# A change to a kernel

A Trainium2 kernel in raw Bass. Each change is traced through the code before it is run; then its result is given, and at the end why.

## The inputs

From the reference program:

~~~python
kernel_name = 'mk_cond_resid_d4_seqx_r4_a94a6c'
~~~

The reference program's inputs, by name, type and shape:

~~~text
x: float32 [4, 512, 256]
cond_8: float32 [4, 8]
L0_cond_skill_gate: float32 [8, 256, 1024]
L0_cond_skill_up: float32 [8, 256, 1024]
L0_cond_skill_down: float32 [8, 1024, 256]
L0_cond_shared_gate: float32 [256, 1024]
L0_cond_shared_up: float32 [256, 1024]
L0_cond_shared_down: float32 [1024, 256]
L1_cond_W_up: float32 [8, 512, 256]
L1_cond_b_up: float32 [8, 512]
L1_cond_W_gate: float32 [8, 512, 256]
L1_cond_b_gate: float32 [8, 512]
L1_cond_W_down: float32 [8, 256, 512]
L1_cond_b_down: float32 [8, 256]
L2_cond_weight: float32 [8, 256, 256]
L2_cond_mask: float32 [256, 256]
L2_cond_bias: float32 [256]
L3_cond_W_base: float32 [256, 256]
L3_cond_b_base: float32 [256]
L3_cond_As: float32 [8, 16, 256]
L3_cond_Bs: float32 [8, 256, 16]
~~~

## The kernel

This version passes the check below. Parts that the changes do not touch are left out, as marked.

~~~python
import numpy as np
import concourse.bass as bass
from concourse import mybir
from contextlib import ExitStack
F32 = mybir.dt.float32
F32R = mybir.dt.float32r
I32 = mybir.dt.int32
U32 = mybir.dt.uint32
ALU = mybir.AluOpType
ACT = mybir.ActivationFunctionType
AX = mybir.AxisListType
P = 128
B, S, D = 4, 512, 256
# ... lines 14 to 17 left out
KD = D // P
NQ = S // P
MLP_CHUNKS = I0 // P
C1 = H1 // P
RAW_SLOTS = 3
W_SLOTS = 4
KIND = 2 * 3
# ... lines 25 to 27 left out
HALF = S // 2
PAIRED = {0: 0, 2: 6}
JOINT = 2
SHARED = 2
OWN = (SHARED + 2 * MLP_CHUNKS, SHARED + 2 * MLP_CHUNKS, 2 * MLP_CHUNKS, 2 * MLP_CHUNKS)
# ... lines 33 to 37 left out
PRODUCTS, COPIES, SUMS, PARTS = 7, 3, 4, 3
# ... lines 39 to 61 left out
CA_HI_AT = {7: 0, 15: 1}
# ... lines 63 to 125 left out
def raw_slot(j):
    return (j - 1) % RAW_SLOTS
def raw_landed(j):
    return 64 * ((j - 1) // RAW_SLOTS + (raw_slot(j) > 0))
SLOTS = [[i % 4 if i < UNIT_AT[0] else i % 2 for i in range(OWN[0])],
# ... lines 131 to 135 left out
    earlier = [(b2, i2) for b2, i2 in IN_ORDER[:IN_ORDER.index((b, i))] if SLOTS[b2][i2] == SLOTS[b][i]]
    return earlier[-1] if earlier else None
X_LAST = 4 * JOINT + KD
def build(nc, t):
    ctx = ExitStack()
    with ctx:
        def sb(name, shape, dt=F32):
            return ctx.enter_context(nc.sbuf_tensor(name, shape, dt))
        def sem(name):
            return ctx.enter_context(nc.semaphore(name))
        raw = sb("raw", [P, RAW_SLOTS, KIND, 2 * P])
        w_hi = sb("w_hi", [P, W_SLOTS, KIND, P], F32R)
        w_lo = sb("w_lo", [P, W_SLOTS, KIND, P], F32R)
        res_hi = sb("res_hi", [P, 2, KIND, P], F32R)
        res_lo = sb("res_lo", [P, 2, KIND, P], F32R)
        early = sb("early", [P, B * NQ * D])
        x_nat = early[:, :].rearrange("p (b q d) -> p b q d", b=B, q=NQ)
        w2_raw = early[:, :].rearrange("p (g k d) -> p g (k d)", g=E, k=KD)
        x_hi = sb("x_hi", [P, KD, B * S], F32R)
        x_lo = sb("x_lo", [P, KD, B * S], F32R)
# ... lines 156 to 208 left out
        ident = sb("ident", [P, P])
# ... lines 210 to 237 left out
        bank_a = [ctx.enter_context(nc.psum_tensor(f"bank_a{n}", [P, S], F32)) for n in range(2)]
        bank_b = [ctx.enter_context(nc.psum_tensor(f"bank_b{n}", [P, S], F32)) for n in range(2)]
        out0 = ctx.enter_context(nc.psum_tensor("out0", [P, KD, S], F32))
        tail = ctx.enter_context(nc.psum_tensor("tail", [P, KD, S], F32))
# ... lines 242 to 244 left out
        first_down_in = [sem(f"first_down_in{c}") for c in range(2)]
        x0_in = [sem(f"x0_in{k}") for k in range(KD)]
# ... lines 247 to 276 left out
        a_ready = sem("a_ready")
        b_ready = sem("b_ready")
# ... lines 279 to 287 left out
        tail_free = sem("tail_free")
# ... lines 289 to 291 left out
        x_hi_ready = sem("x_hi_ready")
# ... lines 293 to 300 left out
        weights_lo = sem("weights_lo")
        bias1_staged = sem("bias1_staged")
        mine_staged = sem("mine_staged")
        out_ready = sem("out_ready")
        warm_ready = sem("warm_ready")
        x0_turned = sem("x0_turned")
        x0_copied = sem("x0_copied")
# ... lines 308 to 314 stand in the diff
        bank0_done = sem("bank0_done")
        end_down = sem("end_down")
        end_hi = sem("end_hi")
        end_f = sem("end_f")
        end_lo = sem("end_lo")
        end_rows = sem("end_rows")
        t_step = sem("t_step")
# ... lines 322 to 335 left out
        xs_last = early[:, 0:KD * S].rearrange("p (k s) -> p k s", k=KD)
        out_last = early[:, KD * S:KD * S + NQ * D].rearrange("p (q d) -> p q d", q=NQ)
        xs_last_hi = w_hi[:, 0:2, :, :].rearrange("p s n m -> p (s n m)")[:, 0:KD * S].rearrange("p (k s) -> p k s", k=KD)
        xs_last_lo = w_lo[:, 0:2, :, :].rearrange("p s n m -> p (s n m)")[:, 0:KD * S].rearrange("p (k s) -> p k s", k=KD)
        ca_last_hi = w_hi[:, 0:2, :, :].rearrange("p s n m -> p (s n m)")[:, KD * S:KD * S + KD * D]
        ca_last_lo = w_lo[:, 0:2, :, :].rearrange("p s n m -> p (s n m)")[:, KD * S:KD * S + KD * D]
        def w1_chunk(b, c):
            if b <= JOINT:
                return tuple(w[:, c].rearrange("p n m -> p (n m)") for w in (w1_hi, w1_lo))
            return tuple(x[:, c // 2, (c % 2) * KIND * P:(c % 2 + 1) * KIND * P] for x in (x_hi, x_lo))
        sums_of = lambda b: tail if b % 2 else out0
        spare_of = lambda b: out0 if b % 2 else tail
        bank_x, bank_y = ({b: banks[pair_tile(b)] for b in PAIRED} for banks in (bank_a, bank_b))
# ... lines 349 to 355 left out
        out_pair = out_sb[:, :, :].rearrange("p (k q) d -> p k (q d)", k=KD)
        t_tiles = {0: (out_pair[:, 0], sums_flat, xs[:, 0], out_pair[:, 1]),
                   2: (out_pair[:, 0], sums_flat, c3[:, :], out_pair[:, 1])}
        def main_blocks(m):
            return slice(16 * (m % 2), 16 * (m % 2) + 4)
        def sum_blocks(m):
            return slice(16 * (m % 2) + 4, 16 * (m % 2) + 8)
        def down_blocks(b, m):
            place = 8 + 2 * ((m + (0 if b else 1)) % 3)
            return slice(place, place + 2)
        def combined(b, x, n):
            start = (n // 2 + (0 if b else JOINT)) * S
            return x[:, n % 2, start:start + S]
# ... lines 369 to 374 stand in the diff
            return arg_l[b:b + 1, n:n + 1].bitcast(I32)
        def opcode_index(b):
            return arg_l[b:b + 1, 0:1].bitcast(I32)
        weight_slots = [(res_hi, res_lo, 0), (res_hi, res_lo, 1), (w_hi, w_lo, 2), (w_hi, w_lo, 3), (w_hi, w_lo, 0), (w_hi, w_lo, 1)]
        def split_slots(b, i):
            hi, lo, n = weight_slots[SLOTS[b][i]]
            return hi[:, n], lo[:, n]
        def own_raw(b, i):
            j = piece_of("own", b, i)
            return raw[:, raw_slot(j), :, (i % 2) * P:(i % 2 + 1) * P]
        def pair_raw(b, m):
            c = FIRST_JOINT[b] + m
            j = piece_of("joint", b, c)
            return raw[:, raw_slot(j), :, (c % 2) * P:(c % 2 + 1) * P], raw_in[raw_slot(j)], raw_landed(j)
        @block.sync
        def _(sp):
            def load_piece(j, gate, up, down):
                slot, (kind, b, c) = raw_slot(j), PIECE_ORDER[j]
                if j >= RAW_SLOTS:
                    kind2, b2, c2 = PIECE_ORDER[j - RAW_SLOTS]
                    if kind2 == "own":
                        sp.wait_ge(split_lo, splits_done(b2, c2 + 1) + (j == RAW_SLOTS))
                    else:
                        sp.wait_ge(pair_w_lo, PARTS * (PAIRED[b2] + c2 + 1 - FIRST_JOINT[b2]) + 2)
                m = c if kind == "joint" or (b < JOINT and c < SHARED) else (c - (SHARED if b < JOINT else 0)) % MLP_CHUNKS
                cols = slice(m * P, (m + 2) * P)
                if j == 1:
                    return load_by_chunk(slot, m, gate, up, down)
                for n, w in ((0, gate), (2, up)):
                    sp.dma_start(raw[:, slot, n:n + 2, :],
                                 w.rearrange("(k p) i -> p k i", p=P)[:, :, cols]).then_inc(raw_in[slot], 16)
                for half_n in range(2):
                    sp.dma_start(raw[:, slot, 4:6, half_n * P:(half_n + 1) * P],
                                 down[(m + half_n) * P:(m + half_n + 1) * P, :]
                                 .rearrange("p (j d) -> p j d", j=KD)).then_inc(raw_in[slot], 16)
            def load_by_chunk(slot, m, gate, up, down):
                for c in range(2):
                    place, rows = slice(c * P, (c + 1) * P), slice((m + c) * P, (m + c + 1) * P)
                    for n, w in ((0, gate), (2, up)):
                        sp.dma_start(raw[:, slot, n:n + 2, place],
                                     w.rearrange("(k p) i -> p k i", p=P)[:, :, rows]).then_inc(skill_in[c], 16)
                    sp.dma_start(raw[:, slot, 4:6, place], down[rows, :].rearrange("p (j d) -> p j d", j=KD)).then_inc(skill_in[c], 16)
            shared = [t["L0_cond_shared_" + n] for n in ("gate", "up", "down")]
            skill = [t["L0_cond_skill_" + n] for n in ("gate", "up", "down")]
            def skill_rows(b, n):
                e = sp.value_load(skill_index(b, n), min_val=0, max_val=E - 1)
                return [w[bass.ds(e, 1)].rearrange("a r c -> (a r) c") for w in skill]
            def load_l1(e, raw1, name):
                w = t["L1_cond_" + name][bass.ds(e, 1)].rearrange("a (n j) (k q i) -> q j (a k) n i", j=32, q=4, i=32)
                for q in range(4):
                    sp.dma_start(raw1[32 * q:32 * (q + 1)].rearrange("j k (n i) -> j k n i", i=32), w[q])\
                        .then_inc(w1_in, 16)
            l1_weights = ((raw_gate1, "W_gate"), (raw_down1, "W_down"), (raw_up1, "W_up"))
            x_rows = t["x"].rearrange("b (q p) d -> b p q d", q=NQ)
            def load_x(b):
                blocks = t["x"][b].rearrange("(n j) (k q i) -> q j k n i", j=32, q=4, i=32)
# ... lines 431 to 442 stand in the diff
            def first_l1(n):
                sp.wait_ge(*((l3_turn, 2), (l3_lo, 1))[n % 2])
                load_l1(sp.value_load(opcode_index(0), min_val=0, max_val=E - 1), *l1_weights[n])
            def later_l1(b):
                sp.wait_ge(turn_f, 3 * C1 * b)
                e = sp.value_load(opcode_index(b), min_val=0, max_val=E - 1)
                for turned_x, (raw1, name) in enumerate(l1_weights[1:] + l1_weights[:1], start=1):
                    if b == 1 and turned_x > 1:
                        sp.wait_ge(x_turn, turned_x)
                    load_l1(e, raw1, name)
            sp.wait_ge(route_step, 2)
            for j, (kind, b, c) in enumerate(PIECE_ORDER):
# ... lines 455 to 457 left out
                if kind == "own" and own_skill >= 0 and own_skill % MLP_CHUNKS == 0:
                    rows = skill_rows(b, own_skill // MLP_CHUNKS)
                load_piece(j, *(rows if kind == "own" and own_skill >= 0 else shared))
# ... lines 461 to 468 left out
                if (kind, b, c) == ("own", 1, 6):
                    sp.wait_ge(turn_f, 3 * C1)
# ... lines 471 to 474 left out
            def store_tiles(b, place, tiles, rows_ready):
                sp.wait_ge(out_ready, rows_ready)
                sp.dma_start(t["out"][b].rearrange("(q p) d -> p q d", q=NQ)[:, tiles], place[:, tiles]).then_inc(last_stored, 16)
            store_tiles(JOINT, out_sb, slice(0, 2), 2 * JOINT + 1)
# ... lines 479 to 481 left out
            sp.wait_ge(last_stored, 96)
        @block.gpsimd
        def _(pool):
            nc.gpsimd.memset(ident[:, :], 0.0).then_inc(const_pool, 1)
# ... lines 486 to 489 left out
            def share(ins):
                share_steps[0] += 1
                ins.then_inc(share_step, 1)
# ... lines 493 to 506 left out
            for q in range(4):
                rows = slice(32 * q, 32 * (q + 1))
# ... lines 509 to 526 left out
            pool.wait_ge(x0_turned, KD)
# ... lines 528 to 539 left out
            def store(b):
                pool.wait_ge(out_ready, 2 * (b + 1))
                pool.dma_start(t["out"][b].rearrange("(q p) d -> p q d", q=NQ), out_sb[:, :, :]).then_inc(rows_moved, 16)
# ... lines 543 to 567 left out
        def _(act):
            def split(b, i):
# ... lines 570 to 572 left out
                else:
                    act.wait_ge(raw_in[raw_slot(j)], raw_landed(j))
# ... lines 575 to 589 left out
                nc.scalar.activation(split_slots(b, i)[0], own_raw(b, i), ACT.Copy).then_inc(split_hi, 1)
            def units_before(b):
                return sum(n for b2, n in UNITS.items() if b2 < b)
            def activate(b, n, func, bias=None):
                g = hiddens_before(b) + n
                act.wait_ge(a_ready, g + 1)
# ... lines 596 to 599 left out
                nc.scalar.activation(hid[:, tile_of(g)], bank_a[tile_of(g)][:, :], func, **kw).then_inc(act_ready, 1)
            def hidden_hi(b, n):
# ... lines 602 to 606 left out
                nc.scalar.activation(hid_hi[:, tile_of(g)], hid[:, tile_of(g)], ACT.Copy).then_inc(hid_hi_ready, 1)
            def l3_operand_hi():
                act.wait_ge(l3_in, 48)
                nc.scalar.activation(a3_hi[:, :], a3, ACT.Copy).then_inc(l3_hi, 1)
                act.wait_ge(l3_f, 1)
                for b in range(B):
                    nc.scalar.activation(b3_y_hi[:, b * D:(b + 1) * D], b3_t[:, :], ACT.Copy, scale=y_lora[:, b:b + 1]).then_inc(l3_hi, 1)
            def later_x_hi(b):
# ... lines 615 to 617 left out
                nc.scalar.activation(x_hi[:, :, b * S:(b + 1) * S], x_turned[b].rearrange("p (k s) -> p k s", k=KD), ACT.Copy)\
                    .then_inc(x_hi_ready, 1)
            def turn_chunk_hi(b, c):
                act.wait_ge(turn_f, 3 * (C1 * b + c + 1))
                nc.scalar.activation(w1_chunk(b, c)[0], turned_w, ACT.Copy).then_inc(turn_hi, 1)
# ... lines 623 to 633 left out
            def combined_hi(b, which):
                steps = 4 * (b // JOINT)
                for n, step in which:
                    act.wait_ge(t_step, steps + step)
                    nc.scalar.activation(combined(b, x_hi, n), t_tiles[b][n], ACT.Copy).then_inc(t_hi, 1)
# ... lines 639 to 646 left out
            def pair_down_hi(b, m):
                blocks, _, _ = pair_raw(b, m)
                wait(act, pair_down, 2 * (PAIRED[b] + m - 2))
                nc.scalar.activation(w_hi_blocks[:, down_blocks(b, m)], blocks[:, 4:6], ACT.Copy).then_inc(pair_w_hi, 1)
            def pair_gates_hi(b, m):
# ... lines 652 to 660 left out
                nc.scalar.activation(w_hi_blocks[:, main_blocks(m)], blocks[:, 0:4], ACT.Copy).then_inc(pair_w_hi, 1)
            def pair_sums_hi(b, m):
                act.wait_ge(pair_w_sum, SUMS * (PAIRED[b] + m + 1))
                nc.scalar.activation(w_hi_blocks[:, sum_blocks(m)], sums[:, :, :], ACT.Copy).then_inc(pair_w_hi, 1)
            def pair_hidden_hi(b, m, n):
# ... lines 666 to 670 left out
                full, hi, _ = pair_tiles[b][n]
                nc.scalar.activation(hi, full, ACT.Copy).then_inc(pair_hid_hi, 1)
            def pair_unit(b, m):
# ... lines 674 to 682 left out
                nc.scalar.activation(first_copy[b], bank_x[b][:, :], ACT.Copy).then_inc(pair_copy, 1)
# ... lines 684 to 699 left out
                nc.scalar.activation(low_sum, bank_x[b][:, :], ACT.Copy).then_inc(pair_copy, 1)
# ... lines 701 to 704 left out
                nc.scalar.activation(high_sum, bank_y[b][:, :], ACT.Copy).then_inc(pair_copy, 1)
# ... lines 706 to 720 left out
            def weights_split_hi(hi, whole, ready):
                act.wait_ge(*ready)
                nc.scalar.activation(hi[:, :], whole, ACT.Copy).then_inc(weights_hi, 1)
            def residual_hi(b, stage):
                if b - 1 in PAIRED and stage == 0:
                    act.wait_ge(pair_down, 2 * units_before(b))
                for k in range(KD):
                    act.wait_ge(xs_ready, 4 * (b - 1) + 2 * stage + k + 1)
                    nc.scalar.activation(xs_hi[:, k], xs[:, k], ACT.Copy).then_inc(xs_hi_ready, 1)
            def closing():
# ... lines 731 to 733 left out
                for m in range(2 * C1):
                    activate(b, OWN[b] + m, ACT.Silu, (bias1, bias1_last)[m // C1][:, m % C1:m % C1 + 1])
                    hidden_hi(b, OWN[b] + m)
                    if m == 0:
                        for k in range(KD):
                            act.wait_ge(xs_ready, X_LAST + k + 1)
                            nc.scalar.activation(xs_last_hi[:, k], xs_last[:, k], ACT.Copy).then_inc(xs_hi_ready, 1)
                    if m == C1:
                        for k in range(KD):
                            act.wait_ge(xs_ready, X_LAST + KD + k + 1)
                            nc.scalar.activation(xs_hi[:, k], xs[:, k], ACT.Copy).then_inc(xs_hi_ready, 1)
                for n in range(2 * KD):
                    k, h = n // 2, n % 2
                    act.wait_ge(end_f, n + 1)
                    nc.scalar.activation(xs_last_hi[:, k, h * HALF:(h + 1) * HALF], xs_last[:, k, h * HALF:(h + 1) * HALF],
                                         ACT.Copy).then_inc(end_hi, 1)
                for q in (1, 3):
                    act.wait_ge(out_ready, 2 * JOINT + 4 + q)
                    act.dma_start(t["out"][b].rearrange("(q p) d -> p q d", q=NQ)[:, q:q + 1], out_last[:, q:q + 1])\
                       .then_inc(last_stored, 16)
            def first_head():
                for i in range(UNIT_AT[0]):
                    activate(0, i, ACT.Gelu_apprx_tanh)
                    if i == 0:
                        hidden_hi(0, i)
                    if i + SPLIT_AHEAD <= UNIT_AT[0]:
                        split(0, i + SPLIT_AHEAD)
                    if i:
# ... lines 762 to 768 stand in the diff
                        l3_operand_hi()
                    if i in T_HI_AT:
                        combined_hi(0, T_HI_AT[i])
                    if i == MAIN_AT:
                        pair_main_hi(0, 0)
                    if i == SUMS_AT[0] + 1:
# ... lines 775 to 777 left out
            def second():
                b = 1
                for i in range(OWN[b]):
# ... lines 781 to 799 left out
                    if i in CA_HI_AT:
                        done = CA_HI_AT[i]
                        weights_split_hi(ca_hi, out0[:, 1, :], (tail_ready, tails_before(done) + product_of(done, "ca")))
# ... lines 803 to 828 left out
            def pair_rest():
                b = JOINT + 1
                for i in range(OWN[b]):
# ... lines 832 to 840 left out
                        residual_hi(b, 0)
                    if i == C_PLACE[b] + 1:
                        weights_split_hi(c3_hi, c3[:, :], (weights_f, b + 1))
                    if i == A_REST_SPLIT:
                        weights_split_hi(a2_hi, a2[:, :], (a2_step, A_STEPS * (b + 1)))
                    if i in REST_LO_AT:
                        turn_chunk_hi(b, REST_LO_AT[i])
# ... lines 848 to 866 stand in the diff
            for m in range(UNITS[0]):
                pair_unit(0, m)
            second()
            pair_head()
            for m in range(UNITS[JOINT]):
                pair_unit(JOINT, m)
# ... lines 873 to 875 left out
        def _(dve):
            def split(b, i):
                dve.wait_ge(split_hi, highs_done(b, i))
                hi, lo = split_slots(b, i)
                nc.vector.tensor_tensor(lo, own_raw(b, i), hi.bitcast(F32), ALU.subtract).then_inc(split_lo, 1)
            def hidden(b, n, weight=None, bias=None):
                g = hiddens_before(b) + n
                dve.wait_ge(act_ready, g + 1)
                dve.wait_ge(b_ready, g + 1)
                tile, bank = hid[:, tile_of(g)], bank_b[tile_of(g)][:, :]
                if bias is not None:
                    ins = nc.vector.scalar_tensor_tensor(tile, bank, bias, tile, ALU.add, ALU.mult)
                elif weight is not None:
                    ins = nc.vector.scalar_tensor_tensor(tile, bank, weight, tile, ALU.mult, ALU.mult)
                else:
                    ins = nc.vector.tensor_tensor(tile, bank, tile, ALU.mult)
                ins.then_inc(hid_ready, 1)
            def hidden_lo(b, n):
                tile = tile_of(hiddens_before(b) + n)
                dve.wait_ge(hid_hi_ready, hiddens_before(b) + n + 1)
                nc.vector.tensor_tensor(hid_lo[:, tile], hid[:, tile], hid_hi[:, tile].bitcast(F32),
                                        ALU.subtract).then_inc(hid_lo_ready, 1)
# ... lines 898 to 906 left out
            def turn_chunk_lo(b, c):
                dve.wait_ge(turn_f, 3 * (C1 * b + c + 1))
                dve.wait_ge(turn_hi, C1 * b + c + 1)
                hi, lo = w1_chunk(b, c)
                nc.vector.tensor_tensor(lo, turned_w, hi.bitcast(F32), ALU.subtract).then_inc(turn_lo, 1)
# ... lines 912 to 937 left out
            def a2_step_n(b, n):
                wait(dve, a2_step, b * A_STEPS + n)
                if n == 0:
                    dve.wait_ge(w2_in, 48)
                    dve.wait_ge(picks_in, 16)
                    ins = nc.vector.tensor_scalar(a2[:, :], w2_raw[:, 0, :], picks[:, b, 2:3], None, ALU.mult)
                elif n < E:
                    ins = nc.vector.scalar_tensor_tensor(a2[:, :], w2_raw[:, n, :], picks[:, b, 2 + n:3 + n], a2[:, :],
                                                         ALU.mult, ALU.add)
                elif n == E:
                    ins = nc.vector.tensor_tensor(a2[:, :], a2[:, :], mask_nat[:, :], ALU.mult)
                else:
                    for k in range(KD):
                        block_k = a2[:, k * D + k * P:k * D + (k + 1) * P]
                        ins = nc.vector.tensor_tensor(block_k, block_k, ident[:, :], ALU.add)
                        if k == 0:
                            ins.then_inc(a2_step, 1)
                ins.then_inc(a2_step, 1)
# ... lines 956 to 959 left out
            def weights_split_lo(b, n, hi, lo, whole):
                dve.wait_ge(weights_hi, 3 * b + n)
                nc.vector.tensor_tensor(lo[:, :], whole, hi[:, :].bitcast(F32), ALU.subtract).then_inc(weights_lo, 1)
# ... lines 963 to 967 left out
            def x_sum(b):
                for k in range(KD):
                    cols = batch_cols(b)
                    nc.vector.tensor_tensor((xs if b <= JOINT else xs_last)[:, k], x_lo[:, k, cols].bitcast(F32),
                                            x_hi[:, k, cols].bitcast(F32), ALU.add).then_inc(xsum_ready, 1)
# ... lines 973 to 995 left out
            def closing():
                b = B - 1
                rows_done = tails_before(b) + product_of(b, "out")
                for m in range(2 * C1):
# ... lines 1000 to 1004 left out
                    if m == 0:
                        dve.wait_ge(xsum_ready, KD * B)
                        for k, done in enumerate(((bank0_done, 1), (down_done, hiddens_before(B)))):
                            dve.wait_ge(*done)
                            nc.vector.tensor_tensor(xs_last[:, k], tail[:, k, :], xs_last[:, k], ALU.add).then_inc(xs_ready, 1)
# ... lines 1010 to 1030 left out
                for h in range(2):
                    for k in range(KD):
                        dve.wait_ge(end_hi, 2 * k + h + 1)
                        nc.vector.tensor_tensor(half(xs_last_lo, k, h), half(xs_last, k, h), half(xs_last_hi, k, h).bitcast(F32),
                                                ALU.subtract).then_inc(end_lo, 1)
# ... lines 1036 to 1041 left out
            def closing_lo(n, lo, full, hi):
                for k in range(KD):
                    dve.wait_ge(xs_hi_ready, X_LAST + n + k + 1)
                    nc.vector.tensor_tensor(lo[:, k], full[:, k], hi[:, k].bitcast(F32), ALU.subtract).then_inc(xs_lo_ready, 1)
# ... lines 1046 to 1048 left out
            def chain(ins):
                steps[0] += 1
                ins.then_inc(prep_step, 1)
# ... lines 1052 to 1055 left out
            def later_x_lo(b):
                dve.wait_ge(x_turn, b)
                dve.wait_ge(x_hi_ready, KD + b)
                cols = slice(b * S, (b + 1) * S)
                nc.vector.tensor_tensor(x_lo[:, :, cols], x_turned[b].rearrange("p (k s) -> p k s", k=KD),
                                        x_hi[:, :, cols].bitcast(F32), ALU.subtract).then_inc(x_lo_ready, 1)
# ... lines 1062 to 1097 left out
            def l3_operand_lo():
# ... lines 1099 to 1101 left out
                for b in range(B):
                    cols = slice(b * D, (b + 1) * D)
# ... lines 1104 to 1229 left out
            def beside_l1(c):
# ... lines 1231 to 1237 left out
                elif c == 1:
                    dve.wait_ge(t_step, 7)
                    nc.vector.tensor_tensor(out_pair[:, 0], out_pair[:, 0], c3[:, :], ALU.subtract).then_inc(t_step, 1)
                    nc.vector.tensor_tensor(c3[:, :], sums_flat, c3[:, :], ALU.subtract).then_inc(t_step, 1)
# ... lines 1242 to 1259 left out
            def pair_sums(b, m):
                blocks, landed, count = pair_raw(b, m)
                done = SUMS * (PAIRED[b] + m)
# ... lines 1263 to 1268 left out
                dve.wait_ge(pair_w_sum, done + 1)
                nc.vector.tensor_tensor(sums[:, 1], sums[:, 0], blocks[:, 0], ALU.add).then_inc(pair_w_sum, 1)
                dve.wait_ge(pair_w_sum, done + 3)
                nc.vector.tensor_tensor(sums[:, 3], sums[:, 1], blocks[:, 1], ALU.add).then_inc(pair_w_sum, 1)
            def pair_main_lo(b, m, which=(0, 1)):
                blocks, _, _ = pair_raw(b, m)
                for n in which:
                    part, place = ((blocks[:, 0:4], main_blocks(m)), (blocks[:, 4:6], down_blocks(b, m)))[n]
# ... lines 1277 to 1279 left out
            def pair_sums_lo(b, m):
                dve.wait_ge(pair_w_hi, PARTS * (PAIRED[b] + m + 1))
                nc.vector.tensor_tensor(w_lo_blocks[:, sum_blocks(m)], sums[:, :, :], w_hi_blocks[:, sum_blocks(m)].bitcast(F32),
                                        ALU.subtract).then_inc(pair_w_lo, 1)
            def pair_hidden_lo(b, m, n):
                dve.wait_ge(pair_hid_hi, 2 * (PAIRED[b] + m) + n + 1)
                full, hi, lo = pair_tiles[b][n]
                nc.vector.tensor_tensor(lo, full, hi.bitcast(F32), ALU.subtract).then_inc(pair_hid_lo, 1)
# ... lines 1288 to 1407 left out
            nc.vector.memset(filler.bitcast(F32), 1.0).then_inc(warm_ready, 1)
            nc.vector.memset(ones[:, :], 1.0).then_inc(const_dve, 1)
            def first_down_parts(c):
                part = raw[:, raw_slot(0), 4:6, c * P:(c + 1) * P]
                dve.wait_ge(first_down_in[c], 16)
                nc.vector.tensor_copy(res_hi[:, c, 4:6], part).then_inc(first_down_hi, 1)
# ... lines 1414 to 1436 stand in the diff
                .then_inc(second_lo, 1)
            first_head()
            for m in range(UNITS[0]):
                pair_unit(0, m)
            second()
            pair_head()
# ... lines 1443 to 1447 left out
        def _(pe):
# ... lines 1449 to 1456 left out
            def gate_or_up(b, pair, half, weights, v_hi, v_lo):
                (hi, lo), n = weights, 2 * half
                bank = (bank_a, bank_b)[half][tile_of(hiddens_before(b) + pair)]
                for k in range(KD):
                    ins = product(bank[:, :], hi[:, n + k], lo[:, n + k], v_hi(k), v_lo(k), k == 0, k == KD - 1)
                ins.then_inc((a_ready, b_ready)[half], 1)
            def down(b, n, weights, banks, start, stop):
                hi, lo = weights
                tile = tile_of(hiddens_before(b) + n)
                pe.wait_ge(hid_hi_ready, hiddens_before(b) + n + 1)
                for j in range(KD):
                    nc.tensor.matmul(banks[:, j, :], hi[:, 4 + j], hid_hi[:, tile], start=start, stop=False)
                    nc.tensor.matmul(banks[:, j, :], lo[:, 4 + j], hid_hi[:, tile], start=False, stop=False)
                pe.wait_ge(hid_lo_ready, hiddens_before(b) + n + 1)
                for j in range(KD):
                    ins = nc.tensor.matmul(banks[:, j, :], hi[:, 4 + j], hid_lo[:, tile], start=False, stop=stop)
                ins.then_inc(down_done, 1)
            def wait_pair_free(b, pair):
# ... lines 1475 to 1495 stand in the diff
                if (b, i) == (0, 2):
                    pe.wait_ge(split_lo, splits_done(0, 1))
                elif b or i >= 2:
                    pe.wait_ge(split_lo, splits_done(b, i))
                else:
                    pe.wait_ge(second_lo, 1)
                gate_up(b, hidden_of(b, i), split_slots(b, i),
                        lambda k: x_hi[:, k, batch_cols(b)], lambda k: x_lo[:, k, batch_cols(b)])
            def l0_down(b, i):
# ... lines 1505 to 1510 left out
                down(b, hidden_of(b, i), split_slots(b, i), sums_of(b), i == 0 and b in PAIRED, False)
            def last_down(b):
                down(b, -1, split_slots(b - 1, OWN[b - 1] - 1), tail, False, True)
            def last_down_banks():
                hi, lo = split_slots(B - 1, OWN[B - 1] - 1)
                tile = tile_of(hiddens_before(B) - 1)
                pe.wait_ge(hid_lo_ready, hiddens_before(B))
                for j, done in ((0, bank0_done), (1, down_done)):
                    product(tail[:, j, :], hi[:, 4 + j], lo[:, 4 + j], hid_hi[:, tile], hid_lo[:, tile], False, True)\
                        .then_inc(done, 1)
# ... lines 1521 to 1529 left out
            def c_product(b):
                if b == 0:
                    pe.wait_ge(tail_free, 1)
# ... lines 1533 to 1537 left out
                for k in range(KD):
                    rows, cols = slice(k * P, (k + 1) * P), bass.ds(b * D, D)
                    ins = product(spare_of(b)[:, 0, k * D:(k + 1) * D], a3_hi[:, rows], a3_lo[:, rows],
                                  b3_y_hi[:, cols], b3_y_lo[:, cols], True, True)
                ins.then_inc(tail_ready, 1)
            def ca_product(b):
# ... lines 1544 to 1551 left out
                for j in range(KD):
                    for k in range(KD):
                        rows = slice(k * D + j * P, k * D + (j + 1) * P)
                        cols = slice(k * D, (k + 1) * D)
                        ins = product(place[:, 1, j * D:(j + 1) * D], a2_hi[:, rows], a2_lo[:, rows],
                                      c3_hi[:, cols], c3_lo[:, cols], k == 0, k == KD - 1)
                ins.then_inc(tail_ready, 1)
            def x4_tiles(tiles, bank_of):
                for q in tiles:
                    rows = slice(q * P, (q + 1) * P)
                    for k in range(KD):
                        cols = slice(k * D, (k + 1) * D)
                        ins = product(bank_of(q), xs_hi[:, k, rows], xs_lo[:, k, rows], ca_hi[:, cols], ca_lo[:, cols],
                                      k == 0, k == KD - 1)
                return ins
            def x4(b):
                pe.wait_ge(xs_lo_ready, 4 * (b - 1) + 4)
                pe.wait_ge(weights_lo, 3 * b)
                x4_tiles(range(NQ), lambda q: spare_of(b)[:, q // 2, (q % 2) * D:(q % 2 + 1) * D]).then_inc(tail_ready, 1)
            def closing():
# ... lines 1572 to 1594 left out
                (hi, lo), tile = chunk_weights(m), tile_of(hiddens_before(B) + m)
                pe.wait_ge(hid_hi_ready, hiddens_before(B) + m + 1)
                for j in range(KD):
                    nc.tensor.matmul(tail[:, j, :], hi[:, 4 + j], hid_hi[:, tile], start=False, stop=False)
                    nc.tensor.matmul(tail[:, j, :], lo[:, 4 + j], hid_hi[:, tile], start=False, stop=False)
                    pe.wait_ge(hid_lo_ready, hiddens_before(B) + m + 1)
                    nc.tensor.matmul(tail[:, j, :], hi[:, 4 + j], hid_lo[:, tile], start=False, stop=True).then_inc(end_down, 1)
                pe.wait_ge(out_ready, 2 * JOINT + 1)
                x4_tiles((3,), lambda q: out0[:, 0, 0:D]).then_inc(tail_ready, 1)
                banks = (bank_a[0], bank_b[0], bank_a[1], bank_b[1])
                rows = lambda q: slice(q * P, (q + 1) * P)
                def high_rows(k, h):
                    cols = slice(k * D, (k + 1) * D)
                    pe.wait_ge(end_hi, 2 * k + h + 1)
                    for q in (2 * h, 2 * h + 1):
                        nc.tensor.matmul(banks[q][:, 0:D], xs_last_hi[:, k, rows(q)], ca_last_hi[:, cols], start=k == 0, stop=False)
                        nc.tensor.matmul(banks[q][:, 0:D], xs_last_hi[:, k, rows(q)], ca_last_lo[:, cols], start=False, stop=False)
                def low_rows(h):
                    pe.wait_ge(end_lo, KD * (h + 1))
                    for q in (2 * h, 2 * h + 1):
                        for k in range(KD):
                            ins = nc.tensor.matmul(banks[q][:, 0:D], xs_last_lo[:, k, rows(q)], ca_last_hi[:, k * D:(k + 1) * D],
                                                   start=False, stop=k == KD - 1)
                        ins.then_inc(end_rows, 1)
                high_rows(0, 0)
                high_rows(0, 1)
                high_rows(1, 0)
# ... lines 1622 to 1631 stand in the diff
                    l0_gate_up(0, i)
                    if i == C_PLACE[0]:
                        c_product(0)
                    if i:
                        l0_down(0, i - 1)
            def second():
# ... lines 1638 to 1660 left out
            def pair_product_of(b0, m, k):
                start = 16 * (m % 2)
                cols = lambda x, b, j: x[:, j, b * S:(b + 1) * S]
                bank_x_, bank_y_ = bank_x[b0], bank_y[b0]
                bank, block, n = ((bank_x_, 0, (b0, 0)), (bank_y_, 1, (b0, 1)), (bank_x_, 5, 1), (bank_y_, 6, 2),
# ... lines 1666 to 1671 left out
                nc.tensor.matmul(bank[:, :], w2, v_hi, start=False, stop=True, skip_group_check=not begin).then_inc(pair_product, 1)
            def pair_down_of(b, m, n):
# ... lines 1674 to 1676 left out
                _, hi, lo = pair_tiles[b][1 - n]
                blocks = down_blocks(b, m)
                for j in range(KD):
                    ins = product((out0, tail)[n][:, j, :], w_hi_blocks[:, blocks.start + j], w_lo_blocks[:, blocks.start + j],
                                  hi, lo, m == 0 and n == 1, m + 1 == UNITS[b] and n == 0)
                ins.then_inc(pair_down, 1)
            def first_unit_end(b, n, weights, v_hi, v_lo):
# ... lines 1684 to 1689 left out
                nc.tensor.matmul(bank[:, :], lo[:, 3], v_hi(1), start=False, stop=True).then_inc(b_ready, 1)
# ... lines 1691 to 1825 left out
~~~

## The check

Each version is built for the chip and then run in the instruction-level simulator with its race detector on. The run must end, and the outputs must be finite and agree with the reference within bounds. A version can fail by a data race, a semaphore race, a deadlock, NaN or inf, wrong values, a read of memory that it has not written, or a refusal by the build. The simulator fills memory that was never written with NaN and refuses most reads of bytes that still belong to an earlier tile. The race detector takes semaphore waits and drains, with what follows from them, as order. Queue order serves between TensorE's matmuls and transposes, except in the row-tile case below; on another engine it does not order a compute instruction's write after an earlier compute instruction's read, whatever the distance. It also counts as data races, when nothing orders them, two engines on one PSUM bank and 32-partition quadrant, reads included; two matmuls from different row tiles of one tiling mode into one bank and quadrant; and two Pool instructions in which different Q7 cores both read or both write the same 16 partitions, the cores being counted from each operand's start partition. A wait on an engine's compute instruction covers its earlier compute instructions. Most reads of SBUF or PSUM bytes last written under another tensor's name are refused, padding included.

## Change 1, to the kernel above

~~~diff
--- before.py
+++ after.py
@@ -308,7 +308,7 @@
         first_hi = sem("first_hi")
         first_lo = sem("first_lo")
         first_x_lo = sem("first_x_lo")
-        first_in = [sem(f"first_in{k}") for k in range(KD)]
+        first_in = sem("first_in")
         second_hi = sem("second_hi")
         second_lo = sem("second_lo")
         first_down_hi = sem("first_down_hi")
@@ -369,6 +369,8 @@
         def wait(eng, semaphore, value):
             if not (isinstance(value, int) and value <= 0):
                 eng.wait_ge(semaphore, value)
+        def turned_half(h):
+            return tail[:, h, :].rearrange("p (k s) -> p k s", k=KD)
         def batch_cols(b):
             return bass.ds(b * S, S)
         def skill_index(b, n):
@@ -431,12 +433,11 @@
                 for q in range(4):
                     sp.dma_start(x_landed[b][32 * q:32 * (q + 1)].rearrange("j (k n i) -> j k n i", k=KD, i=32),
                                  blocks[q]).then_inc(x_in[b], 16)
-            for k in range(KD):
-                cols = slice(k * P, (k + 1) * P)
-                sp.dma_start(x_nat[:, 0, :, cols], x_rows[0][:, :, cols]).then_inc(x0_in[k], 16)
-                for n, w in ((0, shared[0]), (2, shared[1])):
-                    if (k, n) != (0, 0):
-                        sp.dma_start(raw[:, raw_slot(0), n + k, 0:P], w[k * P:(k + 1) * P, 0:P]).then_inc(first_in[k], 16)
+            for h in range(2):
+                sp.dma_start(x_nat[:, 0, 2 * h:2 * h + 2, :], x_rows[0][:, 2 * h:2 * h + 2, :]).then_inc(x0_in[h], 16)
+                if h == 0:
+                    sp.dma_start(raw[:, raw_slot(0), 2:4, 0:P],
+                                 shared[1].rearrange("(k p) i -> p k i", p=P)[:, :, 0:P]).then_inc(first_in, 16)
             for n, w in ((0, shared[0]), (2, shared[1])):
                 sp.dma_start(raw[:, raw_slot(0), n:n + 2, P:2 * P],
                              w.rearrange("(k p) i -> p k i", p=P)[:, :, P:2 * P]).then_inc(second_in, 16)
@@ -762,7 +763,7 @@
                         hidden_hi(0, i)
                     if 0 <= i - X0_COPY_AT < KD:
                         k = i - X0_COPY_AT
-                        nc.scalar.activation(out_pair[:, k], tail[:, k, :], ACT.Copy).then_inc(x0_copied, 1)
+                        nc.scalar.activation(out_pair[:, :, k * HALF:(k + 1) * HALF], turned_half(k), ACT.Copy).then_inc(x0_copied, 1)
                     if i == X1_HI_AT:
                         later_x_hi(1)
                     if i == L3_HI_AT:
@@ -848,19 +849,21 @@
                     if i == CA_LAST + 1:
                         weights_split_hi(ca_last_hi, spare_of(b)[:, 1, :], (tail_ready, tails_before(b) + product_of(b, "ca")))
             act.dma_start(logits[:, :], t["cond_8"]).then_inc(cond_in, 16)
-            act.dma_start(raw[:, raw_slot(0), 0, 0:P], t["L0_cond_shared_gate"][0:P, 0:P]).then_inc(first_in[0], 16)
+            act.dma_start(raw[:, raw_slot(0), 0:2, 0:P],
+                          t["L0_cond_shared_gate"].rearrange("(k p) i -> p k i", p=P)[:, :, 0:P]).then_inc(first_in, 16)
             act.wait_ge(const_dve, 1)
             nc.scalar.activation(spare[0:B, 1:2], ones[:, 0:1], ACT.Exp)
             act.wait_ge(route_step, 3)
             nc.scalar.activation(expo[:, :], logits[:, :], ACT.Exp, bias=neg_max[:, :],
                                  accum_out=zsum[:, :]).then_inc(exp_done, 1)
             nc.scalar.activation(spare[0:B, 2:3], ones[:, 0:1], ACT.Gelu_apprx_tanh)
-            for k in range(KD):
-                act.wait_ge(x0_turned, k + 1)
-                nc.scalar.activation(x_hi[:, k, 0:S], tail[:, k, :], ACT.Copy).then_inc(x_hi_ready, 1)
-                rows = slice(k * P, (k + 1) * P)
+            for h in range(2):
+                act.wait_ge(x0_turned, h + 1)
+                cols = slice(h * HALF, (h + 1) * HALF)
+                nc.scalar.activation(x_hi[:, :, cols], turned_half(h), ACT.Copy).then_inc(x_hi_ready, 1)
+                rows = slice(h * P, (h + 1) * P)
                 act.dma_start(raw[:, raw_slot(0), 4:6, rows], t["L0_cond_shared_down"][rows, :].rearrange("p (j d) -> p j d", j=KD))\
-                   .then_inc(first_down_in[k], 16)
+                   .then_inc(first_down_in[h], 16)
             act.wait_ge(second_in, 32)
             nc.scalar.activation(res_hi[:, 1, 0:4], raw[:, raw_slot(0), 0:4, P:2 * P], ACT.Copy).then_inc(second_hi, 1)
             first_head()
@@ -1414,23 +1417,24 @@
                 dve.wait_ge(first_down_hi, c + 1)
                 nc.vector.tensor_tensor(res_lo[:, c, 4:6], part, res_hi[:, c, 4:6].bitcast(F32), ALU.subtract)\
                     .then_inc(split_lo, 1)
-            def first_parts(k):
-                part = raw[:, raw_slot(0), k:4:2, 0:P]
-                dve.wait_ge(first_in[k], 32)
-                nc.vector.tensor_copy(res_hi[:, 0, k:4:2], part).then_inc(first_hi, 1)
-                dve.wait_ge(first_hi, k + 1)
-                nc.vector.tensor_tensor(res_lo[:, 0, k:4:2], part, res_hi[:, 0, k:4:2].bitcast(F32), ALU.subtract)\
+            def first_parts_hi():
+                dve.wait_ge(first_in, 32)
+                nc.vector.tensor_copy(res_hi[:, 0, 0:4], raw[:, raw_slot(0), 0:4, 0:P]).then_inc(first_hi, 1)
+            def first_parts_lo():
+                dve.wait_ge(first_hi, 1)
+                nc.vector.tensor_tensor(res_lo[:, 0, 0:4], raw[:, raw_slot(0), 0:4, 0:P], res_hi[:, 0, 0:4].bitcast(F32), ALU.subtract)\
                     .then_inc(first_lo, 1)
-            def first_x_parts(k):
-                dve.wait_ge(x_hi_ready, k + 1)
-                nc.vector.tensor_tensor(x_lo[:, k, 0:S], tail[:, k, :], x_hi[:, k, 0:S].bitcast(F32), ALU.subtract)\
-                    .then_inc(tail_free if k else first_x_lo, 1)
+            def first_x_parts(h):
+                dve.wait_ge(x_hi_ready, h + 1)
+                cols = slice(h * HALF, (h + 1) * HALF)
+                nc.vector.tensor_tensor(x_lo[:, :, cols], turned_half(h), x_hi[:, :, cols].bitcast(F32), ALU.subtract)\
+                    .then_inc(tail_free if h else first_x_lo, 1)
             route_maximum()
             route_top2()
             route_norm()
-            first_parts(0)
+            first_parts_hi()
             first_x_parts(0)
-            first_parts(1)
+            first_parts_lo()
             first_x_parts(1)
             dve.wait_ge(second_hi, 1)
             nc.vector.tensor_tensor(res_lo[:, 1, 0:4], raw[:, raw_slot(0), 0:4, P:2 * P], res_hi[:, 1, 0:4].bitcast(F32), ALU.subtract)\
@@ -1475,21 +1479,30 @@
                 if pair >= 2 or b:
                     pe.wait_ge(hid_ready, same_tile_before(hiddens_before(b) + pair) + 1)
             def first_gate_up():
-                (hi, lo), cols = split_slots(0, 0), slice(0, S)
-                banks = ((bank_a[0][:, :], 0), (bank_b[0][:, :], 2))
-                for k in range(KD):
-                    pe.wait_ge(first_hi, k + 1)
-                    pe.wait_ge(x_hi_ready, k + 1)
+                hi, lo = split_slots(0, 0)
+                banks = ((bank_a[0], 0), (bank_b[0], 2))
+                pe.wait_ge(first_hi, 1)
+                for h in range(2):
+                    cols = slice(h * HALF, (h + 1) * HALF)
+                    pe.wait_ge(x_hi_ready, h + 1)
                     for bank, n in banks:
-                        nc.tensor.matmul(bank, hi[:, n + k], x_hi[:, k, cols], start=k == 0, stop=False)
-                    pe.wait_ge(first_lo, k + 1)
+                        for k in range(KD):
+                            nc.tensor.matmul(bank[:, cols], hi[:, n + k], x_hi[:, k, cols], start=k == 0, stop=False)
+                    if h == 0:
+                        first_low_x(0, banks, hi, cols)
+                    pe.wait_ge(first_lo, 1)
                     for bank, n in banks:
-                        nc.tensor.matmul(bank, lo[:, n + k], x_hi[:, k, cols], start=False, stop=False)
-                    pe.wait_ge(tail_free if k else first_x_lo, 1)
-                    for (bank, n), done in zip(banks, (a_ready, b_ready)):
-                        ins = nc.tensor.matmul(bank, hi[:, n + k], x_lo[:, k, cols], start=False, stop=k == KD - 1)
-                        if k == KD - 1:
-                            ins.then_inc(done, 1)
+                        for k in range(KD):
+                            nc.tensor.matmul(bank[:, cols], lo[:, n + k], x_hi[:, k, cols], start=False, stop=h == 0 and k == KD - 1)
+                    if h == 1:
+                        first_low_x(1, banks, hi, cols)
+            def first_low_x(h, banks, hi, cols):
+                pe.wait_ge(tail_free if h else first_x_lo, 1)
+                for (bank, n), done in zip(banks, (a_ready, b_ready)):
+                    for k in range(KD):
+                        ins = nc.tensor.matmul(bank[:, cols], hi[:, n + k], x_lo[:, k, cols], start=False, stop=h == 1 and k == KD - 1)
+                    if h == 1:
+                        ins.then_inc(done, 1)
             def l0_gate_up(b, i):
                 if b == 0 and i == 0:
                     return first_gate_up()
@@ -1622,10 +1635,11 @@
                 low_rows(0)
                 high_rows(1, 1)
                 low_rows(1)
-            def turn_first_x(k):
-                pe.wait_ge(x0_in[k], 16)
-                for q in range(NQ):
-                    ins = nc.tensor.transpose(tail[:, k, q * P:(q + 1) * P], x_nat[:, 0, q, k * P:(k + 1) * P], ident[:, :])
+            def turn_first_x(h):
+                pe.wait_ge(x0_in[h], 16)
+                for k in range(KD):
+                    for q in (2 * h, 2 * h + 1):
+                        ins = nc.tensor.transpose(turned_half(h)[:, k, (q % 2) * P:(q % 2 + 1) * P], x_nat[:, 0, q, k * P:(k + 1) * P], ident[:, :])
                 ins.then_inc(x0_turned, 1)
             def first_head():
                 for i in range(UNIT_AT[0]):
~~~

### Trace

1. Hunks in order.
- `first_in` becomes one semaphore instead of a list.
- New `turned_half(h)`: PSUM `tail[:, h, :]` viewed as `[P, 2, 256]`.
- SP loads: x by row halves on `x0_in[h]`; the up weights as one DMA into `raw[:, raw_slot(0), 2:4, 0:P]` on `first_in`.
- ACT `first_head`: the `out_pair` copy writes a column half of both k from `turned_half(k)`.
- ACT start: the gate weights as one DMA into `raw[..., 0:2, 0:P]` on `first_in`; `x_hi[:, :, cols]` copied by half; the `first_down_in` index is renamed.
- DVE: `first_parts` splits into hi and lo over blocks 0:4 (`first_hi`, `first_lo` each reach 1); `first_x_parts` works by half.
- PE `first_gate_up` and `first_low_x`: groups by column half in `bank_a[0]`, `bank_b[0]`; flags, `a_ready`, `b_ready`.
- PE `turn_first_x(h)`: transposes into `turned_half(h)`.

2. Shapes. KD = 256/128 = 2, NQ = 4, HALF = 256, `raw_slot(0)` = (-1) % 3 = 2. `tail` is `[128, 2, 512]` fp32, so `tail[:, h, :]` is 2048 bytes, one bank. `turned_half(h)` is `[128, 2, 256]`, matching `x_hi[:, :, cols]` and `out_pair[:, :, k*HALF:(k+1)*HALF]` (`out_pair` is `[128, 2, 512]`). The x DMA moves `[128, 2, 256]` on each side, and each weight DMA `[128, 2, 128]`. PSUM is read only by ACT and DVE, each instruction with one PSUM input. No allocation grows, and there is one semaphore fewer.

3. Do the DMA counts reach their waits? `first_in` gets 16 from the SP DMA (only at h = 0) and 16 from the ACT DMA, total 32; `dve.wait_ge(first_in, 32)` needs both in full. `x0_in[0]` and `x0_in[1]` have one DMA each and are waited at 16. Blocks 0:2 hold gate k = 0, 1 and blocks 2:4 hold up k = 0, 1, the same layout as the old `n + k`. All four blocks are written under the name `raw` before `first_parts_hi` reads them.

4. Transposes. h = 0: q = 0, 1 for k = 0, 1 go to bank columns 0:128, 128:256, 256:384, 384:512. h = 1: q = 2, 3, with `q % 2` = 0, 1, fill the second bank likewise. DMA h brings q = 2h, 2h+1 with all 256 columns, exactly what is read after `pe.wait_ge(x0_in[h], 16)`. Token s = q·128 + p lands at h·256 + (q % 2)·128 + p, so `x_hi[:, k, s]` keeps its meaning. `x0_turned` still ends at 2, meeting `pool.wait_ge(x0_turned, KD)`; what Pool does after it is in lines left out.

5. Can two engines meet on a `tail` bank? Bank h is written only by `turn_first_x(h)`. ACT reads it after `x0_turned` ≥ h+1, DVE after `x_hi_ready` ≥ h+1. ACT reads it again for `out_pair` inside `first_head`, with no printed wait before the copy, but `activate(0, 0)` comes earlier with `act.wait_ge(a_ready, 1)`. In the new code `a_ready` is incremented in `first_low_x(1)`, after `pe.wait_ge(tail_free, 1)`, which follows `first_x_parts(1)`, the later of both DVE reads. That chain orders the second ACT read after both.

6. Old waits removed from PE: `first_hi` ≥ 1, 2; `first_lo` ≥ 1, 2; `x_hi_ready` ≥ 1, 2; `first_x_lo`, `tail_free` ≥ 1. The new ones, by operand:
- `hi[:, 0:4]`: `first_hi` ≥ 1, covering all four blocks.
- `x_hi` half h: `x_hi_ready` ≥ h+1.
- `lo`: `first_lo` ≥ 1.
- `x_lo` half 0: `first_x_lo` ≥ 1; half 1: `tail_free` ≥ 1.
`x_hi_ready` still reaches 2 here, so `later_x_lo`'s `KD + b` holds. No printed line waits for `first_hi` or `first_lo` at 2.

7. DVE neighbours and cycles. Order: `first_parts_hi`, `first_x_parts(0)`, `first_parts_lo`, `first_x_parts(1)`. The same-engine read of `res_hi` is guarded by `dve.wait_ge(first_hi, 1)`. PE asks for `first_hi`, `x_hi_ready` 1, `first_x_lo`, `first_lo`, `x_hi_ready` 2, `tail_free`, which DVE and ACT supply needing only DMAs and `x0_turned`. The calls of `turn_first_x` are in lines left out. No printed wait forms a cycle.

8. Does the second half's `start` spoil the first half's sums? Each of `bank_a[0]`, `bank_b[0]` is one 2 KiB bank. The Trainium skill, "PSUM — Partial Sum Buffer", states that a `first_mm` matmul clears the written-bits of the whole bank on the quadrants written, not the data, and that a later matmul without it overwrites where the bit is clear. Sequence for `bank_a[0]`:
- h = 0, columns 0:256: hi·x_hi k = 0 (start), k = 1; hi·x_lo k = 0, 1; lo·x_hi k = 0, k = 1 (stop).
- h = 1, columns 256:512: hi·x_hi k = 0 (start), k = 1; lo·x_hi k = 0, 1; hi·x_lo k = 0, k = 1 (stop).
All six half-0 matmuls precede the half-1 start, and the same page says matmuls start and complete in program order. The clear then touches bits of columns 0:256 that no matmul of this group writes again, and their data stays. `bank_b[0]` runs the same with n = 2. Each half has six terms, the old three products times two k.

9. Are the stop flags one per group? At h = 0, `first_low_x` has `stop=h == 1 and ...`, false, and the lo loop stops at k = 1. At h = 1 the lo loop has `stop=h == 0 and ...`, false, and `first_low_x` stops at k = 1. Each group is closed before the next opens in that bank.

10. Are the banks read while PE still writes them? `a_ready` is attached to the last matmul into `bank_a[0]` (h = 1, k = 1 of `first_low_x`); only `bank_b[0]` matmuls follow. `b_ready` sits on the last matmul into `bank_b[0]`. Both increment once, as before, and the readers wait on them: `act.wait_ge(a_ready, g + 1)` and `dve.wait_ge(b_ready, g + 1)`.

11. Readers of `out_pair`. Formerly `x0_copied` = 1 meant `out_pair[:, 0]` was complete; now it means columns 0:256 of both k, and the whole of either row needs 2. After the second copy the contents equal the old ones: `out_pair[:, k, s]` is x transposed. `t_tiles[0]` uses `out_pair[:, 0]` and `out_pair[:, 1]`. The waits on `x0_copied` are in lines left out. Likewise `first_x_lo` now covers half 0 of both k; its only printed waiter is `first_low_x(0)`.

12. Later writers of `tail`. `c_product(0)` has `spare_of(0)` = `tail` and writes `tail[:, 0, ...]` after `pe.wait_ge(tail_free, 1)`. The changed copies read the same bank at the same i as before (bank k at i = `X0_COPY_AT` + k), so bank and position of each read are unchanged; the remaining waits of `c_product` are left out.

13. Weighing. No printed line gives a race, an unmet wait or a wrong sum. The riskiest new access is the half-1 `start=k == 0` matmul into a bank holding half 0's result, closed by `if h == 0: first_low_x(0, banks, hi, cols)` and the lo loop, which finish half 0 first. The open risk is an unseen wait on `x0_copied` at 1 before a read of a full `out_pair` row, which would be a race. On the printed lines, the version is expected to pass.

Verdict before the run: it passes the check (chance of passing: 77 in 100).

### Result

The version passed the check.

## Why change 1 passed

A near version failed with a data race:

~~~text
PsumBankConflict: PSUM bank conflict (core 0): PE WRITE(tail) and the earlier Activation READ(tail) both use PSUM bank 6, partitions 0-31, and nothing orders them: the earlier instruction is Activation instruction #6 and engine PE is only synchronized with Activation instructions through #0.
Prior Instruction I-1078 : ACT Activation wait:S[x0_turned]>=1 out=[dt.float32r@x_hi_set:[[4096, 128], [2048, 2], [1, 256]]] in=[dt.float32@tail_set:[[1024, 128], [512, 2], [1, 256]], 0, 1, 0] func=ActivationFunctionType.Copy  update:S[x_hi_ready]++1
[cut]
~~~

From that version to this one:

~~~diff
--- before.py
+++ after.py
@@ -370,4 +370,6 @@
             if not (isinstance(value, int) and value <= 0):
                 eng.wait_ge(semaphore, value)
+        def turned_half(h):
+            return tail[:, h, :].rearrange("p (k s) -> p k s", k=KD)
         def batch_cols(b):
             return bass.ds(b * S, S)
@@ -762,5 +764,5 @@
                     if 0 <= i - X0_COPY_AT < KD:
                         k = i - X0_COPY_AT
-                        nc.scalar.activation(out_pair[:, k], tail[:, k, :], ACT.Copy).then_inc(x0_copied, 1)
+                        nc.scalar.activation(out_pair[:, :, k * HALF:(k + 1) * HALF], turned_half(k), ACT.Copy).then_inc(x0_copied, 1)
                     if i == X1_HI_AT:
                         later_x_hi(1)
@@ -859,5 +861,5 @@
                 act.wait_ge(x0_turned, h + 1)
                 cols = slice(h * HALF, (h + 1) * HALF)
-                nc.scalar.activation(x_hi[:, :, cols], tail[:, :, cols], ACT.Copy).then_inc(x_hi_ready, 1)
+                nc.scalar.activation(x_hi[:, :, cols], turned_half(h), ACT.Copy).then_inc(x_hi_ready, 1)
                 rows = slice(h * P, (h + 1) * P)
                 act.dma_start(raw[:, raw_slot(0), 4:6, rows], t["L0_cond_shared_down"][rows, :].rearrange("p (j d) -> p j d", j=KD))\
@@ -1426,5 +1428,5 @@
                 dve.wait_ge(x_hi_ready, h + 1)
                 cols = slice(h * HALF, (h + 1) * HALF)
-                nc.vector.tensor_tensor(x_lo[:, :, cols], tail[:, :, cols], x_hi[:, :, cols].bitcast(F32), ALU.subtract)\
+                nc.vector.tensor_tensor(x_lo[:, :, cols], turned_half(h), x_hi[:, :, cols].bitcast(F32), ALU.subtract)\
                     .then_inc(tail_free if h else first_x_lo, 1)
             route_maximum()
@@ -1638,5 +1640,5 @@
                 for k in range(KD):
                     for q in (2 * h, 2 * h + 1):
-                        ins = nc.tensor.transpose(tail[:, k, q * P:(q + 1) * P], x_nat[:, 0, q, k * P:(k + 1) * P], ident[:, :])
+                        ins = nc.tensor.transpose(turned_half(h)[:, k, (q % 2) * P:(q % 2 + 1) * P], x_nat[:, 0, q, k * P:(k + 1) * P], ident[:, :])
                 ins.then_inc(x0_turned, 1)
             def first_head():
~~~

The weak place is `tail`, where PE writes the second row half of x while ACT copies out the first. In the printed `turn_first_x`, PE waits only on `x0_in[h]`, so no printed wait puts the half-1 transposes after ACT's half-0 copy.

`turned_half(h)`, that is `tail[:, h, :]`, keeps this right: 512 fp32 are 2048 bytes, one bank per half. PE writes `turned_half(1)` while ACT reads `turned_half(0)`.

The near version wrote `tail[:, k, q * P:(q + 1) * P]` and read `tail[:, :, cols]`, so each half spanned both banks. I-1078, waiting `x0_turned` ≥ 1, reads `[[1024, 128], [512, 2], [1, 256]]`: columns 0:256 of both banks. The instruction line of the PE write to bank 6 is cut from the message; it is likely a transpose of `turn_first_x(1)`, which fills 128 of the columns 256:512. The bytes are disjoint, the bank is shared.

The rule comes from the Trainium skill, "PSUM — Partial Sum Buffer": two engines on one bank and quadrant collide even at different addresses, with an error and wrong reads on the chip. The message agrees. That same transpose line stood in the original passing kernel, protected there because each call filled only bank k and ACT read `tail[:, k, :]`. The simulator pass settles nothing about the chip (not run).

The trace in hindsight. No step on which the verdict rests is false. Step 7's "needing only DMAs and `x0_turned`" is too narrow: ACT's `x_hi` copies also stand behind `act.wait_ge(const_dve, 1)` and `act.wait_ge(route_step, 3)`, which the change leaves as they were. Step 5 decided it: "Bank h is written only by `turn_first_x(h)`", resting on the 2048-byte count of step 2; read for the opening phase, as the step uses it, this is the property the near version lacked. Step 8 closed the second risk, the half-1 `start` in `bank_a[0]` and `bank_b[0]`, with six matmuls per half, which recounts.

Steps 4, 7, 11 and 12 rested on left-out lines: Pool after `x0_turned`, the calls of `turn_first_x`, the waits on `x0_copied`, and those of `c_product`. The pass settles these for the simulator: no race on a half-filled `out_pair` row and no cycle was reported.

To carry over. When a change re-splits a PSUM staging tensor so that PE fills one part while another engine reads an earlier part, compute the bank and quadrant of each part: parts on different columns of one bank and quadrant need a wait, parts in separate banks do not.
